# A change to a kernel

A Trainium2 kernel in raw Bass. Each change is traced through the code before it is run; then its result is given, and at the end why.

## The inputs

The reference program's inputs, by name, type and shape:

~~~text
x: float32 [32, 64, 512]
ctx_1024: float32 [32, 64, 128]
mask_SxS2_ff0: float32 [64, 64]
L0_attn_in_proj_w: float32 [18560, 512]
L0_attn_conv_w: float32 [10240, 1, 4]
L0_attn_conv_b: float32 [10240]
L0_attn_dt_bias: float32 [128]
L0_attn_A_log: float32 [128]
L0_attn_D: float32 [128]
L0_attn_norm_w: float32 [8192]
L0_attn_out_w: float32 [512, 8192]
L0_ffn_A: float32 [4, 16, 512]
L0_ffn_B: float32 [4, 512, 16]
L0_ffn_Wr: float32 [4, 512]
~~~

## The kernel

This version passes the check below. Parts that the changes do not touch are left out, as marked.

~~~python
import numpy as np
import concourse.bass as bass
from concourse import mybir
from collections import namedtuple
from contextlib import ExitStack
P = 128
NSEQ, SEQ, HID = 32, 64, 512
TOKENS = NSEQ * SEQ
KT = HID // P
HEADS, HDIM, NSTATE, GROUPS, TAPS = 128, 64, 128, 8, 4
INTER = HEADS * HDIM
HPG = HEADS // GROUPS
CPG = INTER // GROUPS // P
TB = 512
NTB = TOKENS // TB
SPB = TB // SEQ
QT = TB // P
ITERS = NTB * GROUPS
UNITS = 2 + 2 * CPG
CONVS = 2 + CPG
PARAMS = 5 * CONVS + CPG
KV, REP, HD = 8, 4, 16
EXPERTS, RANK = 4, 16
LORA_SCALE = 16.0 / 16.0 ** 0.5
MIDW = EXPERTS * RANK
NTILE = TOKENS // P
ORDER = ["B", "C"] + [f"{kind}{c}" for c in range(CPG) for kind in "XG"]
CONV_ORDER = [u for u in ORDER if u[0] != "G"]
RAW_W, RAW_O = 5, 2
RING_W, RING_O = 6, 4
GATES = 3
SUMS = CPG - 1
def decoder_kernel(nc, x, ctxv, amask, wt, wdt, owt, params, dtb, alog, ffa, ffb,
                   ident, c_mask, c_bd, c_v2, c_eq, out):
    F32, F32R = mybir.dt.float32, mybir.dt.float32r
    ACT, ALU, AX = mybir.ActivationFunctionType, mybir.AluOpType, mybir.AxisListType
    CUM = nc.dram_tensor("cum_scr", [NTB, 2, HEADS, QT, SEQ], F32, kind="Internal").ap()
    WS = nc.dram_tensor("ws_scr", [GROUPS, UNITS, P, 2 * KT * P], F32, kind="Internal").ap()
    OWS = nc.dram_tensor("ows_scr", [GROUPS, CPG, P, 2 * HID], F32, kind="Internal").ap()
    outer = ExitStack()
    with outer:
        def alloc(stack):
            def sb(name, shape, dt=F32, align=None):
                wide = 4 * int(np.prod(shape[1:])) >= 256
                return stack.enter_context(nc.sbuf_tensor(name, shape, dt, align_bytes=align or (64 if wide else 32)))
            return sb
        def sem(name):
            return outer.enter_context(nc.semaphore(name))
        sb = alloc(outer)
        id_sb = sb("id_sb", [P, P])
        half_neg = sb("half_neg", [P, QT])
        ones = sb("ones", [P, 1])
        am = sb("am", [P, SEQ])
        bd = sb("bd", [P, KV // 2])
        v2m = sb("v2m", [P, P])
        eq = sb("eq", [P, EXPERTS * EXPERTS])
        wa = sb("wa", [P, KT, MIDW + EXPERTS])
        cmask = sb("cmask", [P, SEQ])
# ... lines 59 to 69 stand in the diff
        als = sb("als", [P, 1])
        nega = sb("nega", [P, 3])
        acb = sb("acb", [P, 2, QT, HID], align=2048)
        wb = sb("wb", [MIDW, HID])
        p_in = [outer.enter_context(nc.psum_tensor(f"p_in{b}", [P, 512], F32)) for b in range(2)]
        p_y = outer.enter_context(nc.psum_tensor("p_y", [P, 2, 512], F32))
        p_out = [outer.enter_context(nc.psum_tensor(f"p_out{b}", [P, 512], F32)) for b in range(QT)]
        main = ExitStack()
        sb = alloc(main)
# ... lines 79 to 85 stand in the diff
        b_t = sb("b_t", [P, TB])
        c_t = sb("c_t", [P, TB])
        cv = sb("cv", [P, 2, TB])
        x_t = sb("x_t", [P, 2, TB])
        x_tok = sb("x_tok", [P, 2, QT, P])
        sg = sb("sg", [P, GATES, TB])
# ... lines 92 to 99 stand in the diff
        par_all = sb("par_all", [P, GROUPS, PARAMS])
        xt = sb("xt", [P, HID])
        wd = sb("wd", [P, 2, KT, P], F32R)
        dtraw = sb("dtraw", [P, TB])
        d_e = sb("d_e", [P, TB])
        d_s = sb("d_s", [P, TB])
        cum = sb("cum", [P, TB])
        VW = 2 * HD + 2
        TILE_WIDE = (("sc", [2, 2, 2 * KV // 2, SEQ]), ("row", [HID]), ("col", [KT, P]), ("x2s", [HID]))
        TILE_REST = (("p_t", [REP, KV // 2, P]), ("ctx", [P]), ("ctx_t", [P]), ("v2r", [2, P]), ("v2", [2, KV // 2, VW]), ("kbd", [2, KV // 2, SEQ]),
                     ("mid", [MIDW + EXPERTS]), ("midg", [MIDW]), ("m_t", [P]), ("mx", [REP * KV]), ("sm", [REP * KV]), ("rs", [REP * KV]),
                     ("st", [6]), ("mv", [2]), ("ve", [1]), ("rd", [1]), ("nm", [1]), ("nb", [1]), ("pw", [EXPERTS * EXPERTS]), ("pe", [EXPERTS * EXPERTS]),
                     ("rank", [EXPERTS]), ("lmax", [1]), ("gates", [EXPERTS]), ("gsum", [1]))
        Tile = namedtuple("Tile", [name for name, _ in TILE_WIDE + TILE_REST])
        def tile_part(sb, part, tag):
            return {name: sb(f"{name}_{tag}", [MIDW if name == "m_t" else P] + shape) for name, shape in part}
        rest = tile_part(sb, TILE_REST, "l")
        raw = ExitStack()
        sb = alloc(raw)
        raw_w = sb("raw_w", [P, RAW_W, KT * P])
        raw_o = sb("raw_o", [P, RAW_O, HID + 1])
        raw.close()
        wide = ExitStack()
        loop_tile = Tile(**tile_part(alloc(wide), TILE_WIDE, "l"), **rest)
        wide.close()
        loop.close()
        main.close()
        tail = ExitStack()
        sb = alloc(tail)
        tail_tiles = [Tile(**tile_part(sb, TILE_WIDE, q), **tile_part(sb, TILE_REST, q)) for q in range(QT)]
        tail.close()
        const_in = sem("const_in"); const_cp = sem("const_cp"); par_in = sem("par_in")
        x0_in = [sem(f"x0_in{q}") for q in range(QT)]; xt_in = sem("xt_in")
        var_done = sem("var_done"); rstd_done = sem("rstd_done"); xn_done = sem("xn_done")
        xtr_done = sem("xtr_done"); xh_done = sem("xh_done"); xl_done = sem("xl_done")
        dtp_done = sem("dtp_done"); dtr_done = sem("dtr_done")
        wd_in = sem("wd_in"); wdh_done = sem("wdh_done"); wdl_done = sem("wdl_done")
        e_done = sem("e_done"); dtf_done = sem("dtf_done"); dtt_done = sem("dtt_done"); dtk_done = sem("dtk_done")
        cumt_done = sem("cumt_done"); cum_done = sem("cum_done"); cum_st = sem("cum_st")
        raww_in = [sem(f"raww_in{s}") for s in range(RAW_W)]; whi_done = sem("whi_done"); wlo_done = sem("wlo_done")
        rawo_in = [sem(f"rawo_in{s}") for s in range(RAW_O)]; ohi_done = sem("ohi_done"); olo_done = sem("olo_done")
        w_st = [sem(f"w_st{s}") for s in range(RING_W)]; w_ld = [sem(f"w_ld{s}") for s in range(RING_W)]
        o_st = [sem(f"o_st{s}") for s in range(RING_O)]; o_ld = [sem(f"o_ld{s}") for s in range(RING_O)]
        e_in = [sem("e_in0"), sem("e_in1")]; acc_in = [sem("acc_in0"), sem("acc_in1")]
        acc_done = sem("acc_done")
        par_done = sem("par_done"); dpar_done = sem("dpar_done")
        in_done = sem("in_done"); tap0_done = sem("tap0_done"); conv_done = sem("conv_done")
        silu_done = sem("silu_done"); gate_done = sem("gate_done")
        dif_done = sem("dif_done"); clamp_done = sem("clamp_done"); exp_done = sem("exp_done"); cb_done = sem("cb_done"); cbt_done = sem("cbt_done")
        s_done = sem("s_done"); tr_done = sem("tr_done"); xtok_done = sem("xtok_done")
        y_done = sem("y_done"); yread = sem("yread"); g_done = sem("g_done")
        sq_done = sem("sq_done"); ghi_done = sem("ghi_done"); glo_done = sem("glo_done"); ss_done = sem("ss_done")
        out_done = sem("out_done"); ms_done = sem("ms_done"); msv_done = sem("msv_done"); rms_done = sem("rms_done")
        dve_own = sem("dve_own"); act_own = sem("act_own"); tap_own = sem("tap_own"); ln_own = sem("ln_own")
        dif_first = sem("dif_first"); clamp_first = sem("clamp_first"); exp_first = sem("exp_first"); s_first = sem("s_first")
        first_in = [sem(f"first_in{h}") for h in range(2)]
        nega_done = sem("nega_done"); cst_done = sem("cst_done"); hold = sem("hold"); dts_done = sem("dts_done")
        post_const = sem("post_const"); tile_in = sem("tile_in"); tail_in = [sem(f"tail_in{q}") for q in range(QT)]
        var1_done = sem("var1_done"); rstd1_done = sem("rstd1_done"); rd_done = [sem("rd_done0"), sem("rd_done1")]; var2_done = sem("var2_done"); rstd2_done = sem("rstd2_done"); x2_done = sem("x2_done")
        qn_done = sem("qn_done"); qt_done = sem("qt_done"); qtc_done = sem("qtc_done"); ct_done = sem("ct_done"); ctc_done = sem("ctc_done")
        v2_done = sem("v2_done"); v1_done = sem("v1_done"); kbd_done = sem("kbd_done"); part_done = sem("part_done"); sum_done = sem("sum_done")
        qk_done = [sem(f"qk_done{h}") for h in range(2)]; sc_done = [sem(f"sc_done{h}") for h in range(2)]; sc_copied = [sem(f"sc_copied{h}") for h in range(2)]
        mx_done = [sem(f"mx_done{h}") for h in range(2)]; sub_done = [sem(f"sub_done{h}") for h in range(2)]
        pexp_done = [sem(f"pexp_done{h}") for h in range(2)]; pt_done = [sem(f"pt_done{h}") for h in range(2)]
        ptc_done = [sem(f"ptc_done{h}") for h in range(2)]
        pv_done = sem("pv_done"); at_read = sem("at_read");
        fn_done = sem("fn_done"); ft_done = sem("ft_done"); ftc_done = sem("ftc_done"); midp_done = sem("midp_done"); mid_done = sem("mid_done")
        gsub_done = sem("gsub_done"); gexp_done = sem("gexp_done"); mg_done = sem("mg_done"); mt_done = sem("mt_done"); mtc_done = sem("mtc_done")
        dl_done = sem("dl_done"); yo_done = sem("yo_done"); out_st = sem("out_st")
        def number(tb, g):
            return tb * GROUPS + g
        def first(n):
            return isinstance(n, int) and n == 0
        def final(n):
            return isinstance(n, int) and n == ITERS - 1
        def iterations(eng, body):
            for tb in range(NTB):
                for g in range(GROUPS):
                    body(tb, g)
        def coming(tb, g):
# ... lines 180 to 214 left out
        def _(sp):
# ... lines 216 to 259 left out
            sp.dma_start(acb[:, 1, :, :], x[TB:2 * TB, :].rearrange("(h p) d -> p h d", p=P)).then_inc(acc_in[1], 16)
# ... lines 261 to 285 left out
            def body(tb, g):
# ... lines 287 to 309 left out
                for step in range(-1, CPG):
# ... lines 311 to 315 left out
                    if step == 1 and first_g and tb >= 2:
                        sp.wait_ge(x2_done, QT * (tb - 1))
                        sp.dma_start(acb[:, tb % 2, :, :], x[tb * TB:(tb + 1) * TB, :].rearrange("(h p) d -> p h d", p=P)) \
# ... lines 319 to 381 left out
        def _(pe):
            def mm(o, l, r, first, last):
                return nc.tensor.matmul(o, lhsT=l, rhs=r, start=first, stop=last)
            def normal_tile(tile, src, bank):
                pe.wait_ge(xn_done, tile + 1)
                for k in range(KT):
                    ins = nc.tensor.transpose(bank[:, k * P:(k + 1) * P], src[:, k * P:(k + 1) * P], id_sb[:, :])
                ins.then_inc(xtr_done, 1)
            def step_sizes(b):
                j = 0
                for w, a in ((0, 0), (1, 0), (0, 1)):
# ... lines 393 to 396 left out
                    for kt in range(KT):
                        ins = mm(p_y[:, 1, :], wd[:, w, kt, :], xnb[b % 2][:, a, kt, :], j == 0, j == 3 * KT - 1)
# ... lines 399 to 412 left out
            def unit(k, tb, g, n, between=None):
# ... lines 414 to 435 left out
                for w, a in ((0, 0), (0, 1), (1, 0)):
                    if a == 1 and between is not None:
                        to_tokens(between, n)
                    for kt in range(KT):
                        ins = mm(in_bank(k, n), w_ring[:, k % RING_W, w, kt, :], xnb[tb % 2][:, a, kt, :], j == 0, j == 3 * KT - 1)
# ... lines 441 to 605 left out
            def experts_in(t, S, y0):
                pe.wait_ge(fn_done, t + 1)
                for k in range(KT):
                    ins = nc.tensor.transpose(y0[:, k * P:(k + 1) * P], S.row[:, k * P:(k + 1) * P], id_sb[:, :])
                ins.then_inc(ft_done, 1)
            def low_rank(t, S, y0):
                pe.wait_ge(ftc_done, t + 1)
                for k in range(KT):
                    ins = mm(y0[:, 0:MIDW + EXPERTS], S.col[:, k, :], wa[:, k, :], k == 0, k == KT - 1)
# ... lines 615 to 643 left out
            def project(c, tb, n, tiles=range(QT)):
# ... lines 645 to 652 left out
                for h in tiles:
                    tok = slice(h * P, (h + 1) * P)
                    for j, (ga, wo) in enumerate(((g_hi, 0), (g_hi, 1), (g_lo, 0))):
# ... lines 656 to 735 left out
            for h in range(QT):
                tok = slice(h * P, (h + 1) * P)
                for j, (ga, wo) in enumerate(((g_hi, 0), (g_hi, 1), (g_lo, 0))):
# ... lines 739 to 789 left out
        def _(act):
            def copy(dst, src, func=ACT.Copy, **kw):
                return nc.scalar.activation(dst, src, func, **kw)
            def high(tile, dst, bank):
                act.wait_ge(xtr_done, tile + 1)
                copy(dst, bank.rearrange("p (k t) -> p k t", k=KT)).then_inc(xh_done, 1)
# ... lines 796 to 811 left out
            for q in range(QT):
                high(q, xnb[0][:, 0, :, q * P:(q + 1) * P], p_out[q][:, :])
# ... lines 814 to 856 left out
            def silu_table():
                copy(spare[:, :], half_neg[:, 0:1], ACT.Silu)
# ... lines 859 to 872 left out
            def g_high(c, n):
# ... lines 874 to 876 left out
                copy(g_hi[:, c % 2, :], g_f[:, c % 2, :]).then_inc(ghi_done, 1)
# ... lines 878 to 981 left out
            def slot(k, tb, g):
# ... lines 983 to 991 left out
                if k == 3 and coming(tb, g) is not None:
                    tile = coming(tb, g)
                    high(tile, xnb[(tb + 1) % 2][:, 0, :, (tile % QT) * P:(tile % QT + 1) * P], y1)
# ... lines 995 to 1093 left out
        def _(dve):
# ... lines 1095 to 1100 left out
            V.memset(half_neg[:, :], -0.5).then_inc(cst_done, 1)
# ... lines 1102 to 1111 left out
            def moments(tile, src):
# ... lines 1113 to 1116 left out
                V.tensor_scalar(ve[:, 0:1], mv[:, 0, 1:2], 1e-5, None, ALU.add).then_inc(var_done, 1)
# ... lines 1118 to 1123 left out
            def low(tile, dst, hi, bank):
                dve.wait_ge(xh_done, tile + 1)
                V.tensor_tensor(dst, bank.rearrange("p (k t) -> p k t", k=KT), hi.bitcast(F32), ALU.subtract).then_inc(xl_done, 1)
            def lows(q):
                tok = slice(q * P, (q + 1) * P)
                low(q, xnb[0][:, 1, :, tok], xnb[0][:, 0, :, tok], p_out[q][:, :])
# ... lines 1130 to 1136 left out
            V.tensor_scalar(ve[:, :], mv[:, :, 1], 1e-5, None, ALU.add).then_inc(var_done, QT)
# ... lines 1138 to 1149 left out
            def softplus(b, parts):
                half = (slice(0, TB // 2), slice(TB // 2, TB))
# ... lines 1152 to 1245 left out
            def variance(n):
                dve.wait_ge(ms_done, n + 1)
                V.tensor_scalar(msv[:, :], p_y[:, 1, 0:QT], 1.0 / (CPG * P), 1e-5, ALU.mult, ALU.add).then_inc(msv_done, 1)
            def accumulate(tb, n):
# ... lines 1250 to 1252 left out
                dve.wait_ge(rms_done, n + 1)
                for h in range(QT):
                    ins = V.scalar_tensor_tensor(acb[:, tb % 2, h, :], p_out[h][:, :], rms[:, h:h + 1], acb[:, tb % 2, h, :], ALU.mult, ALU.add)
# ... lines 1256 to 1276 left out
            def late(k, tb, g):
# ... lines 1278 to 1287 left out
                if k == 3 and tile is not None:
                    tok = slice((tile % QT) * P, (tile % QT + 1) * P)
                    low(tile, xnb[(tb + 1) % 2][:, 1, :, tok], xnb[(tb + 1) % 2][:, 0, :, tok], y1)
# ... lines 1291 to 1315 left out
            def moments_of(S, src):
                link(V.bn_stats(S.st[:, :], src))
                link(V.bn_aggr(S.mv[:, :], S.st[:, :]))
                return V.tensor_scalar(S.ve[:, :], S.mv[:, 1:2], 1e-5, None, ALU.add)
# ... lines 1320 to 1486 left out
                    late(k, tb, g)
                    if k in (2, 3):
                        spread(k, tb, g)
                    if k == 3:
                        refill_o(k)
            iterations(dve, body)
            expert_row(LOOP_TILES - 1, loop_tile)
            for c in (CPG - 2, CPG - 1):
                skipped(c, ITERS - 1)
                gated(c, ITERS - 1)
            variance(ITERS - 1)
            def moments_and_mean(S, src):
                link(V.bn_stats(S.st[:, :], src))
                link(V.bn_aggr(S.mv[:, :], S.st[:, :]))
                V.tensor_scalar(S.nm[:, :], S.mv[:, 0:1], -1.0, None, ALU.mult)
                return V.tensor_scalar(S.ve[:, :], S.mv[:, 1:2], 1e-5, None, ALU.add)
            def accumulate_tile(q):
                if q == 0:
                    dve.wait_ge(out_done, CPG * ITERS - 1)
                    dve.wait_ge(rms_done, ITERS)
                dve.wait_ge(part_done, q + 1)
                x1 = acb[:, (NTB - 1) % 2, q, :]
                V.scalar_tensor_tensor(x1, p_out[q][:, :], rms[:, q:q + 1], x1, ALU.mult, ALU.add).then_inc(sum_done, 1)
            def stage(k, q, t, S, y0, y1):
                x1 = acb[:, (NTB - 1) % 2, q, :]
                if k == 0:
                    accumulate_tile(q)
                    dve.wait_ge(sum_done, q + 1)
                    moments_and_mean(S, x1).then_inc(var1_done, 1)
                if k in (3, 5):
                    scored(t, S, k // 4, (y0, y1))
                if k in (4, 6):
                    maxima(t, S, k // 2 - 2)
                if k == 10:
                    attended_totals(t, S, (y0, y1))
                    dve.wait_ge(at_read, t + 1)
                    V.tensor_tensor(S.x2s[:, :], S.row[:, :], x1, ALU.add).then_inc(x2_done, 1)
                if k == 11:
                    dve.wait_ge(x2_done, t + 1)
                    moments_and_mean(S, S.x2s[:, :]).then_inc(var2_done, 1)
                if k == 14:
                    logits(t, S)
                if k == 15:
                    experts(t, S)
                if k == 16:
                    result(t, S, y0)
                if k == 17:
                    logits(LOOP_TILES - 1, loop_tile)
                if k == 18:
                    experts(LOOP_TILES - 1, loop_tile)
                if k == 19:
                    result(LOOP_TILES - 1, loop_tile, p_y[:, 0, :])
            waves(stage, TAIL_DVE)
        @block.gpsimd
        def _(pool):
            T = nc.gpsimd.tensor_tensor
            pool.wait_ge(cst_done, 2)
            def deviation(tile):
                pool.wait_ge(var_done, tile + 1)
                T(rstd[:, 0:1], ve[:, 0:1], half_neg[:, 0:1], ALU.pow).then_inc(rstd_done, 1)
            pool.wait_ge(var_done, QT)
            T(rstd[:, :], ve[:, :], half_neg[:, :], ALU.pow).then_inc(rstd_done, QT)
            def w_low(g, k):
                pool.wait_ge(whi_done, UNITS * g + k + 1)
                T(w_ring[:, k % RING_W, 1, :, :].rearrange("p k c -> p (k c)"), raw_w[:, (UNITS * g + k) % RAW_W, :],
                  w_ring[:, k % RING_W, 0, :, :].rearrange("p k c -> p (k c)").bitcast(F32), ALU.subtract).then_inc(wlo_done, 1)
            for k in range(RING_W):
                w_low(0, k)
            def g_low(c, n):
                pool.wait_ge(ghi_done, CPG * n + c + 1)
                T(g_lo[:, c % 2, :], g_f[:, c % 2, :], g_hi[:, c % 2, :].bitcast(F32), ALU.subtract).then_inc(glo_done, 1)
            def sum_squares(c, n):
                if c == 1:
                    if not first(n):
                        pool.wait_ge(ms_done, n)
                    a = g_sq[:, 0, :]
                else:
                    pool.wait_ge(ss_done, SUMS * n + c - 1)
                    a = ss[:, :]
                pool.wait_ge(sq_done, CPG * n + c + 1)
                T(ss[:, :], a, g_sq[:, c % 2, :], ALU.add).then_inc(ss_done, 1)
            def inverse_rms(n):
                pool.wait_ge(msv_done, n + 1)
                T(rms[:, :], msv[:, :], half_neg[:, :], ALU.pow).then_inc(rms_done, 1)
            def deviation_of(t, S, var, done):
                pool.wait_ge(var, t + 1)
                T(S.rd[:, :], S.ve[:, :], half_neg[:, 0:1], ALU.pow).then_inc(done, 1)
            def keys_values(t, S):
                pool.wait_ge(ctc_done, t + 1)
                if t == 0:
                    pool.wait_ge(post_const, 16 * 7)
                T(S.kbd[:, :, :, :], S.ctx_t[:, :].rearrange("p (s t) -> p s t", s=2).unsqueeze(2).broadcast_to([P, 2, KV // 2, SEQ]),
                  bd[:, :].unsqueeze(1).unsqueeze(3).broadcast_to([P, 2, KV // 2, SEQ]), ALU.mult).then_inc(kbd_done, 1)
                T(S.v2[:, :, :, 0:2 * HD], S.v2r[:, :, :].rearrange("p s (g c) -> p s g c", g=KV // 2),
                  v2m[:, :].rearrange("p (g c) -> p g c", g=KV // 2).unsqueeze(1).broadcast_to([P, 2, KV // 2, 2 * HD]), ALU.mult).then_inc(v2_done, 1)
            def shifted(t, S, half):
                pool.wait_ge(mx_done[half], t + 1)
                v, part = S.sc[:, half, :, :, :].rearrange("p j g t -> p (j g) t"), REP * KV // 2
                T(v, v, S.mx[:, half * part:(half + 1) * part].unsqueeze(2).broadcast_to([P, part, SEQ]), ALU.subtract).then_inc(sub_done[half], 1)
            def differences_half(half):
                pool.wait_ge(first_in[half], 32)
                if half == 0:
                    pool.wait_ge(dtk_done, 2)
                else:
                    pool.wait_ge(clamp_first, 1)
                dv = decay[:, 0, quad(half), :, :]
                last = cumk[:, 0, :, quad(half)].rearrange("p q h -> p h q")
                T(dv, dv, last.unsqueeze(3).broadcast_to([P, 4, QT, SEQ]), ALU.subtract).then_inc(dif_first if half == 0 else dif_done, 1)
            def differences(tb, g, blk, n):
                pool.wait_ge(e_in[blk], 32 * (n + blk))
                if isinstance(g, int) and g == 0:
                    pool.wait_ge(dtk_done, 2 * (tb + 1))
                last = cumk[:, tb % 2, :, bass.ds(g * HPG + blk * 8, 8)].rearrange("p q h -> p h q")
                T(decay[:, blk, :, :, :], decay[:, blk, :, :, :], last.unsqueeze(3).broadcast_to([P, 8, QT, SEQ]), ALU.subtract) \
                    .then_inc(dif_done, 1)
            def body(tb, g):
                n = number(tb, g)
                begun = not first(n)
                def refill(step):
                    if tb == 0:
                        for v in units_of(step):
                            gv, k = ahead(g, v)
                            if not (isinstance(gv, int) and gv >= GROUPS):
                                w_low(gv, k)
                if begun:
                    g_low(CPG - 2, n - 1)
                    sum_squares(CPG - 2, n - 1)
                    sum_squares(CPG - 1, n - 1)
                    g_low(CPG - 1, n - 1)
                refill(-1)
                t, u = opening(tb, g), closing(tb, g)
                S = loop_tile
                if u is not None:
                    for half in range(2):
                        shifted(u, S, half)
                for k in range(1, CPG):
                    if k == 1 and begun:
                        differences(tb, g, 1, n)
                    if k == 1 and not begun:
                        for half in range(2):
                            differences_half(half)
                    if k == 1 and begun and coming(tb, g) is not None:
                        deviation(coming(tb, g))
                    if k == 1 and tb == 0 and begun:
                        pool.wait_ge(clamp_done, 2 * n + 2)
                    if begun or k != 2:
                        refill(k - 1)
                    else:
                        pool.wait_ge(g_done, 2)
                        differences(tb, g, 1, n)
                        deviation(coming(tb, g))
                    if k == 5 and t is not None:
                        pool.wait_ge(tile_in, 48 * (t + 1))
                        if t >= 1:
                            pool.wait_ge(pv_done, t)
                        keys_values(t, S)
                    if k == 2 and begun:
                        inverse_rms(n - 1)
                    if k % 2 == 0:
                        g_low(k - 2, n)
                        if k == 2 and tb == 0:
                            g_low(1, n)
                        if k == 2 and not begun:
                            refill(1)
                        if k >= 4:
                            sum_squares(k - 2, n)
                        sum_squares(k - 1, n)
                        if k > 2 or tb >= 1:
                            g_low(k - 1, n)
                    if k == 3 and t is not None:
                        deviation_of(t, S, var1_done, rstd1_done)
                    if k == 7 and u is not None:
                        deviation_of(u, S, var2_done, rstd2_done)
                    if k == 5 and not final(n):
                        nb, ng = (tb + 1, 0) if isinstance(g, int) and g == GROUPS - 1 else (tb, g + 1)
                        differences(nb, ng, 0, n + 1)
                refill(CPG - 1)
            iterations(pool, body)
            g_low(CPG - 2, ITERS - 1)
            g_low(CPG - 1, ITERS - 1)
            def deviation_and_shift(q, t, S, part, var, done):
                pool.wait_ge(var, t + 1)
                T(S.rd[:, :], S.ve[:, :], half_neg[:, 0:1], ALU.pow).then_inc(rd_done[part], 1)
                pool.wait_ge(rd_done[part], q + 1)
                T(S.nb[:, :], S.nm[:, :], S.rd[:, :], ALU.mult).then_inc(done, 1)
            def stage(k, q, t, S, y0, y1):
                if k == 17:
                    inverse_rms(ITERS - 1)
                if k == 0:
                    deviation_and_shift(q, t, S, 0, var1_done, rstd1_done)
                if k == 1:
                    pool.wait_ge(tail_in[q], 48)
                    keys_values(t, S)
                if k in (4, 6):
                    shifted(t, S, k // 2 - 2)
                if k == 11:
                    deviation_and_shift(q, t, S, 1, var2_done, rstd2_done)
            waves(stage, TAIL_POOL)
def c2(a):
    return np.ascontiguousarray(a)
def kernel(**inputs):
    import concourse.bacc as bacc
    from concourse.bass_utils import run_bass_kernel_spmd
    a = {k: np.asarray(v) for k, v in inputs.items()}
    w = a["L0_attn_in_proj_w"]
    gate_w, x_w = w[:INTER], w[INTER:2 * INTER]
    b_w = w[2 * INTER:2 * INTER + GROUPS * NSTATE]
    c_w = w[2 * INTER + GROUPS * NSTATE:2 * INTER + 2 * GROUPS * NSTATE]
    dt_w = w[2 * INTER + 2 * GROUPS * NSTATE:]
    def unit_rows(m, g, name):
        gate, xx, b, c = m
        if name == "B":
            return b[g * P:(g + 1) * P]
        if name == "C":
            return c[g * P:(g + 1) * P]
        src = xx if name[0] == "X" else gate
        o = (g * CPG + int(name[1:])) * P
        return src[o:o + P]
    def k_major(rows):
        return rows.T.reshape(KT, P, P).transpose(1, 0, 2).reshape(P, KT * P)
    wt = c2(np.stack([np.stack([k_major(unit_rows((gate_w, x_w, b_w, c_w), g, u)) for u in ORDER]) for g in range(GROUPS)]))
    wdt = c2(k_major(dt_w))
    cw = np.concatenate([a["L0_attn_conv_w"][:, 0, :], a["L0_attn_conv_b"][:, None]], axis=1)
    cx, cb_, cc = cw[:INTER], cw[INTER:INTER + GROUPS * NSTATE], cw[INTER + GROUPS * NSTATE:]
    dch = np.broadcast_to(a["L0_attn_D"][:, None], (HEADS, HDIM)).reshape(GROUPS, CPG, P)
    params = c2(np.stack([np.concatenate([unit_rows((None, cx, cb_, cc), g, u) for u in CONV_ORDER] + [dch[g].T], axis=1)
                          for g in range(GROUPS)], axis=1))
    owt = a["L0_attn_out_w"].T.reshape(GROUPS, CPG, P, HID)
    nw = a["L0_attn_norm_w"].reshape(GROUPS, CPG, P, 1)
    owt = c2(np.concatenate([owt, nw], axis=3))
    ffa = np.concatenate([a["L0_ffn_A"].reshape(MIDW, HID), a["L0_ffn_Wr"]]).T
    ffa = c2(ffa.reshape(KT, P, MIDW + EXPERTS).transpose(1, 0, 2))
    ffb = c2(a["L0_ffn_B"].transpose(0, 2, 1).reshape(MIDW, HID))
    f = np.float32
    r = np.arange(P)
    c_mask = (r[:, None] % SEQ <= np.arange(SEQ)).astype(f)
    c_bd = (((r[:, None] // HD) % 4 == np.arange(KV // 2)) * HD ** -0.5).astype(f)
    c_v2 = (r[:, None] // SEQ == (r // HD) % 2).astype(f)
    e = np.arange(EXPERTS)
    c_eq = c2(np.broadcast_to((e[None, :] < e[:, None]).astype(f).reshape(1, -1), (P, EXPERTS * EXPERTS)))
    ctx = a["ctx_1024"].reshape(TOKENS, P)
    arrays = {
        "x": c2(a["x"].reshape(TOKENS, HID)), "ctxv": c2(ctx), "amask": c2(a["mask_SxS2_ff0"]),
        "wt": wt, "wdt": wdt, "owt": owt, "params": params,
        "dtb": c2(a["L0_attn_dt_bias"][:, None]), "alog": c2(a["L0_attn_A_log"][:, None]),
# ... lines 1732 to 1738 stand in the diff
    res = run_bass_kernel_spmd(nc, [arrays], core_ids=[0])
    return res.results[0]["out"].reshape(NSEQ, SEQ, HID)
~~~

## The check

Each version is built for the chip and then run in the instruction-level simulator with its race detector on. The run must end, and the outputs must be finite and agree with the reference within bounds. A version can fail by a data race, a semaphore race, a deadlock, NaN or inf, wrong values, a read of memory that it has not written, or a refusal by the build. The simulator fills memory that was never written with NaN and refuses most reads of bytes that still belong to an earlier tile.

## Change 1, to the kernel above

~~~diff
--- before.py
+++ after.py
@@ -59,11 +59,9 @@
         cpar = sb("cpar", [P, 5 * CONVS])
         dpar = sb("dpar", [P, CPG])
         dts = sb("dts", [P, QT, HPG])
-        msv = sb("msv", [P, QT])
-        rms = sb("rms", [P, QT])
         st6 = sb("st6", [P, QT, 6])
         mv = sb("mv", [P, QT, 2])
-        ve = sb("ve", [P, QT])
+        rms = sb("rms", [P, QT])
         rstd = sb("rstd", [P, QT])
         spare = sb("spare", [P, 1])
         dtbs = sb("dtbs", [P, 1])
@@ -79,7 +77,10 @@
         w_ring = sb("w_ring", [P, RING_W, 2, KT, P], F32R, align=2048)
         loop = ExitStack()
         sb = alloc(loop)
-        xnb = [sb(f"xnb{b}", [P, 2, KT, TB], F32R, align=2048) for b in range(2)]
+        ve = sb("ve", [P, QT])
+        xnb = [sb("xnb0", [P, 2, KT, TB], F32R, align=32)]
+        gap = sb("gap", [P, 124], align=16)
+        xnb.append(sb("xnb1", [P, 2, KT, TB], F32R, align=16))
         dtk = sb("dtk", [P, 2, QT, HEADS])
         cumk = sb("cumk", [P, 2, QT, HEADS])
         decay = sb("decay", [P, 2, 8, QT, SEQ])
@@ -92,8 +93,9 @@
         t_y = sb("t_y", [P, 2, TB])
         g_f = sb("g_f", [P, 2, TB])
         o_ring = sb("o_ring", [P, RING_O, 2, HID], F32R, align=2048)
-        g_hi = sb("g_hi", [P, 2, TB], F32R, align=2048)
-        g_lo = sb("g_lo", [P, 2, TB], F32R, align=2048)
+        msv = sb("msv", [P, QT], align=16)
+        g_hi = sb("g_hi", [P, 2, TB], F32R, align=16)
+        g_lo = sb("g_lo", [P, 2, TB], F32R, align=16)
         g_sq = sb("g_sq", [P, 2, TB])
         ss = sb("ss", [P, TB])
         cbt = sb("cbt", [P, QT, SEQ])
@@ -1732,7 +1734,7 @@
         "ffa": ffa, "ffb": ffb, "ident": np.eye(P, dtype=f),
         "c_mask": c_mask, "c_bd": c_bd, "c_v2": c_v2, "c_eq": c_eq,
     }
-    nc = bacc.Bacc("TRN2", target_bir_lowering=False, num_devices=1)
+    nc = bacc.Bacc("TRN2", target_bir_lowering=False, num_devices=1, dynamic_dma_scratch_size=8192)
     aps = {n: nc.dram_tensor(n, v.shape, mybir.dt.from_np(v.dtype), kind="ExternalInput").ap() for n, v in arrays.items()}
     aps["out"] = nc.dram_tensor("out", (TOKENS, HID), mybir.dt.float32, kind="ExternalOutput").ap()
     decoder_kernel(nc, **aps)
~~~

### Trace

1. Hunks in order.
   - Outer scope: `msv` and `ve` leave. `rms` moves behind `mv`.
   - Loop scope: `ve` (16 B) now precedes `xnb0`, which is aligned to 32. `gap` (496 B) follows, then `xnb1`, aligned to 16.
   - Later in the loop scope: `msv` sits between `o_ring` and `g_hi`. `g_hi` and `g_lo` are aligned to 16.
   - Builder: `dynamic_dma_scratch_size=8192`.
   - No instruction, wait, semaphore or PSUM bank changes.

2. Names. `xnb` is still a list of two. `ve`, `msv` and `rms` keep shape [P, 4], so `ve[:, 0:1]`, `msv[:, :]` and `rms[:, h:h + 1]` are legal. `gap` is never accessed. Nothing reads bytes under a name that lost its writer.

3. Addresses, with M the start of `w_ring`. `acb` is 2048-aligned and 16384 B, and `wb` is 2048 B, so M is a multiple of 2048.
   - `w_ring` ends at 24576 (relative to M).
   - Before: `xnb` 24576 to 57344, `dtk` to 61440, `cumk` to 65536, `decay` to 81920, `b_t` to 83968, `c_t` to 86016, `cv` to 90112, `x_t` to 94208, `x_tok` to 98304, `sg` to 104448, `t_y` to 108544, `g_f` to 112640, `o_ring` to 129024.
   - After: `ve` 24576 to 24592, `xnb0` 24608 to 40992, `gap` to 41488, `xnb1` to 57872, `dtk` 57920 to 62016, `cumk` to 66112, `decay` to 82496, `b_t` to 84544, `c_t` to 86592, `cv` to 90688, `x_t` to 94784, `x_tok` to 98880, `sg` to 105024, `t_y` to 109120, `g_f` to 113216, `o_ring` 114688 to 131072, `msv` to 131088, `g_hi` to 135184, `g_lo` to 139280, `g_sq` from 139328.

4. Space. After `g_sq`: 143424, `ss` 145472, `cbt` 146496, `par_all` (1856) 148352, `xt` 150400, `wd` 154496, four 2048 B buffers 162688, `rest` about 177960. The raw pair adds 14344, giving about 192.3 KB. The outer part is under 4096 of small tensors plus 18432, so 22528. The total is about 214860 B. With 16384 of scratch the limit is 212992, which this would exceed. With 8192 of scratch the limit is 8192 B higher, so it fits. Is the smaller scratch starved? It holds SWDGE rings, and the printed gpsimd block issues no DMA.

5. Tail overlay. After `main.close()` the tail tiles start at M again. One tile: wide 14336 (`sc` 8192, `row`, `col`, `x2s`) plus rest 15296, so 29632. Four end near 118528.
   Question: does `inverse_rms(ITERS - 1)`, run inside the tail waves, read a `msv` that a tail tile overwrites? `msv` is at 131072, above 118528. `g_hi` and `g_lo`, read by the last projections, are also above it. `variance` still signals `msv_done`, which `inverse_rms` awaits.

6. `ve` does lie under the tail. Tile 0: `v2r` 23552 to 24576, `v2` 24576 to 25664. `ve` therefore shares the first four columns of tile 0's `v2`. Their printed writer is Pool in `keys_values`, with partition-aligned operands. The last reader of `ve` is Pool in `deviation`, earlier in its stream and gated by `var_done` from the last DVE write. In the tail, moments go to `S.ve`. No live value is lost.

7. Do shifted boundaries expose a live loop buffer to an early tail write? The early ones are the DMA loads of `ctx` and `v2r`.
   - Tile 1: `ctx` 52160, `v2r` 53184 to 54208. Inside `xnb1` before and after.
   - Tile 2: `ctx` 81792 to 82304 touched `decay` and `b_t` before, now only `decay`. `v2r` 82816 to 83840 is `b_t` both times.
   - Tile 3: `ctx` 111424 is in `g_f` slot 1 both times. `v2r` 112448 to 113472 touched `g_f` slot 1 and `o_ring` slot 0, now `g_f` slot 1 and padding.
   The SP waits are left out, but they must already order each of these pairs.

8. Later writes.
   - Tile 1 `mid` and `midg` (57344 to 57920) now touch `xnb1` instead of `dtk`. They are written after tail PE work, which follows the last `unit` matmuls on the in-order PE.
   - Tile 2 `ctx_t` gains the end of `decay`, which its own `ctx` load already had to follow.
   - Tile 3 `kbd` onward falls only in `o_ring` slot 0, formerly slots 0 and 1.
   - Tile 1 `col` meets `xnb0`, `gap` and `xnb1`, the same live pair.
   - The other tile 3 buffers meet the same sets.

9. Raw and wide still share one base behind `rest`, so their relative overlay is unchanged. Alignment: operands need a multiple of the element size, and 16 is a multiple of 4. Whether the builder demands more is not shown.

10. The riskiest new overlap is `ve` under tile 0's `v2`: `pool.wait_ge(var_done, tile + 1)` orders Pool behind DVE's write of `ve`, and DVE's wait for `deviation`'s `rstd_done`, followed by Pool's later wait for DVE's `msv_done`, orders it behind Pool's own read. `msv` is closed by 131072 > 118528. No fault is found, so the forecast is a pass.

Verdict before the run: it passes the check (chance of passing: 88 in 100).

### Result

The version passed the check. It also gave the right result on a Trainium2 chip.

## Why change 1 passed

A near version was refused by the build:

~~~text
AssertionError: ran out of SBUF while allocating tensor raw_o (dt.float32[128, 2, 513]); need 4104B, have 2208B (base=227136, top=229344)
  line 1740, in kernel: decoder_kernel(nc, **aps)
  line 122, in decoder_kernel: raw_o = sb("raw_o", [P, RAW_O, HID + 1])
  line 45, in sb: return stack.enter_context(nc.sbuf_tensor(name, shape, dt, align_bytes=align or (64 if wide else 32)))
~~~

From that version to this one:

~~~diff
--- before.py
+++ after.py
@@ -62,5 +62,5 @@
         st6 = sb("st6", [P, QT, 6])
         mv = sb("mv", [P, QT, 2])
-        ve = sb("ve", [P, QT])
+        rms = sb("rms", [P, QT])
         rstd = sb("rstd", [P, QT])
         spare = sb("spare", [P, 1])
@@ -78,7 +78,7 @@
         loop = ExitStack()
         sb = alloc(loop)
-        rms = sb("rms", [P, 2 * QT], align=32)
+        ve = sb("ve", [P, QT])
         xnb = [sb("xnb0", [P, 2, KT, TB], F32R, align=32)]
-        fill = sb("fill", [P, 124], align=16)
+        gap = sb("gap", [P, 124], align=16)
         xnb.append(sb("xnb1", [P, 2, KT, TB], F32R, align=16))
         dtk = sb("dtk", [P, 2, QT, HEADS])
@@ -1570,5 +1570,5 @@
             def inverse_rms(n):
                 pool.wait_ge(msv_done, n + 1)
-                T(rms[:, 0:QT], msv[:, :], half_neg[:, :], ALU.pow).then_inc(rms_done, 1)
+                T(rms[:, :], msv[:, :], half_neg[:, :], ALU.pow).then_inc(rms_done, 1)
             def deviation_of(t, S, var, done):
                 pool.wait_ge(var, t + 1)
@@ -1735,5 +1735,5 @@
         "c_mask": c_mask, "c_bd": c_bd, "c_v2": c_v2, "c_eq": c_eq,
     }
-    nc = bacc.Bacc("TRN2", target_bir_lowering=False, num_devices=1)
+    nc = bacc.Bacc("TRN2", target_bir_lowering=False, num_devices=1, dynamic_dma_scratch_size=8192)
     aps = {n: nc.dram_tensor(n, v.shape, mybir.dt.from_np(v.dtype), kind="ExternalInput").ap() for n, v in arrays.items()}
     aps["out"] = nc.dram_tensor("out", (TOKENS, HID), mybir.dt.float32, kind="ExternalOutput").ap()
~~~

The tightest place is SBUF space. With `ve`, `gap` and an `xnb` no longer aligned to 2048 in front, `o_ring` (still `align=2048`) starts at 114688 instead of 112640 from `w_ring`, and `g_sq` at 139328 instead of 137216, so the layout grows by 2112 B.

The near version has the same addresses from `xnb0` up to `raw_o`: `ve` and `rms` trade places, and the one in the loop scope (`rms` of 32 B there, `ve` of 16 B here) ends no later than 24608, where `xnb0` starts. It was built without `dynamic_dma_scratch_size=8192`. Its message gives base 227136; less `raw_w` (10240) and 16384 of scratch, that is 200512, exactly 22528 + 177984 from the printed shapes. `raw_o` needs 4104 B and 2208 B are left, so it lacks 1896 B. Halving the scratch frees 8192 B and leaves 6296 B after `raw_o`. Without the 2112 B growth the old kernel fits by 216 B.

The rule, allocation base plus size must not exceed `top=229344`, comes from the message. That the scratch is taken from SBUF comes from the Trainium skill's SBUF page. The printed `gpsimd` block issues no DMA, so no printed line uses the SWDGE rings. The moved overlays are closed for `ve` by `deviation`'s `rstd_done`, which DVE awaits, and Pool's later wait for DVE's `msv_done`, and for `msv` by its place at 131072, above the tail's 118528.

The trace in hindsight. The forecast was right, and step 4 decided it: it found that 16384 B of scratch would overflow and 8192 B fit.

Step 4: "the limit is 212992" is false; `top=229344` less 16384 gives 212960. Its total of about 214860 recounts to 214856.

Step 8: "The other tile 3 buffers meet the same sets" is false. Tile 3's `v2` (113472 to 114560) lay in `o_ring` slot 0 and now lies in padding only. "falls only in `o_ring` slot 0" is also false: `kbd` starts at 114560, 128 B before the ring. Both shifts remove overlap.

Step 7 rested on left-out SP waits, and step 8 partly on left-out PE lines. The pass settles them for this layout, and settles step 9's doubt about 16 B alignment.

To carry over. When a change to alignment or padding moves buffers ahead of one still aligned to 2048, add up the whole stack to the last allocation in bytes, with the DMA scratch included, then recheck which live buffers each overlaid tile now covers.
